# A change to a kernel

A Trainium2 kernel in raw Bass. Each change is traced through the code before it is run; then its result is given, and at the end why.

## The inputs

From the reference program:

~~~python
kernel_name = 'mk_seq_preln_d1_jaxref_r8_a20de1'
~~~

The reference program's inputs, by name, type and shape:

~~~text
L0_attn_x: float32 [8, 512, 128]
L0_attn_Wq: float32 [128, 128]
L0_attn_bq: float32 [128]
L0_attn_Wk: float32 [128, 128]
L0_attn_bk: float32 [128]
L0_attn_Wv: float32 [128, 128]
L0_attn_bv: float32 [128]
L0_attn_Wo: float32 [128, 128]
L0_attn_bo: float32 [128]
L0_ffn_Wqkv: float32 [6, 128, 3072]
L0_ffn_q_scale: float32 [6, 64]
L0_ffn_k_scale: float32 [6, 64]
L0_ffn_Wo: float32 [6, 1024, 128]
L0_ffn_ln_g: float32 [6, 128]
L0_ffn_ln_b: float32 [6, 128]
L0_ffn_W1: float32 [6, 128, 682]
L0_ffn_b1: float32 [6, 682]
L0_ffn_W2: float32 [6, 341, 128]
L0_ffn_b2: float32 [6, 128]
~~~

## The kernel

This version passes the check below. Parts that the changes do not touch are left out, as marked.

~~~python
from contextlib import ExitStack
import numpy as np
import concourse.bass as bass
from concourse import mybir
F32 = mybir.dt.float32
BF16 = mybir.dt.bfloat16
F32R = mybir.dt.float32r
ACT = mybir.ActivationFunctionType
ALU = mybir.AluOpType
AX = mybir.AxisListType.X
P = 128
NSEQ, SEQ, DIM = 8, 512, 128
TOK = NSEQ * SEQ
# ... lines 14 to 16 left out
GROUPS = HEADS * PADH // P
HPG = P // PADH
# ... lines 19 to 23 left out
N_PROBS = 8
# ... lines 25 to 30 left out
DEPTH, HD, WIN = 6, 64, 32
INNER = HEADS * HD
PAIRS = HEADS // 2
HALF_HD = HD // 2
QHEADS = P // HALF_HD
QUADS = HEADS // QHEADS
TOKS = SEQ // 2
STEPS = 2 * QUADS
BLK = 2 * WIN
KEYS = BLK + WIN
NBLK = SEQ // BLK
NB = TOKS // BLK
QK_SCALE = 8.0
DIM_INNER = int(DIM * 4 * 2 / 3)
CHUNKS = [(c, min(P, DIM_INNER - c)) for c in range(0, DIM_INNER, P)]
NC = len(CHUNKS)
MASKED = 1e30
# ... lines 48 to 59 stand in the diff
        wk = sb("s1_wk", [P, GROUPS * P])
        wv = sb("s1_wv", [P, GROUPS * P])
        wo = sb("s1_wo", [P, GROUPS, DIM])
        bq = sb("s1_bq", [P, GROUPS])
        bk = sb("s1_bk", [P, GROUPS])
        bv = sb("s1_bv", [P, GROUPS * P])
        bo = sb("s1_bo", [P, 1])
        mean_w = sb("s1_mean_w", [P, P])
        eps = sb("s1_eps", [P, 1])
        ident = sb("s1_ident", [P, P])
        ident_b = sb("s1_ident_b", [P, P], BF16)
        causal = sb("s1_causal", [P, P])
# ... lines 72 to 77 left out
        q_t = sb("s1_q", [P, SEQ])
        q_split = sb("s1_q_split", [P, SEQ], F32R)
        k_raw = sb("s1_k_raw", [P, SEQ])
        k_t = sb("s1_k", [P, 2, GROUPS, SEQ], F32R)
        q_diag = sb("s1_q_diag", [P, 2, HEADS, SEQ], F32R)
        v = sb("s1_v", [P, 2, QB, GROUPS * P])
        neg_max = sb("s1_neg_max", [P, UNITS])
        den = sb("s1_den", [P, UNITS])
        rden = sb("s1_rden", [P, UNITS])
        probs = sb("s1_probs", [P, N_PROBS, SEQ])
        probs_t = sb("s1_probs_t", [P, 2, HPG, QB, P])
        y_t = sb("s1_y", [P, GROUPS, SEQ])
# ... lines 90 to 96 stand in the diff
                 (bv[:, :], d["a_bv"].partition_broadcast(P)), (bo[:, :], d["a_bo"]),
                 (ident[:, :], d["c_ident"]), (causal[:, :], d["c_causal"]), (own_rows[:, :], d["c_own_rows"])]
        n_loaded = 16 * len(loads)
        block = st.enter_context(nc.Block())
        def seq_of(t, s):
            return t[:, bass.ds(s * SEQ, SEQ)]
        def sequences(eng, prepare, unit, finish):
            def units(s, par, first=False, last=False):
                for t in range(UNITS):
                    unit(s, par, t, first, last)
            prepare(0, 0, 0)
            units(0, 0, first=True)
            with eng.Fori(0, NSEQ // 2 - 1) as pair:
                units(pair * 2 + 1, 1)
                units(pair * 2 + 2, 0)
            units(NSEQ - 1, 1, last=True)
# ... lines 113 to 115 left out
        def event(s, par, t, kind, first):
# ... lines 117 to 119 left out
            if n or i < 0 or g >= GROUPS or i % 3 != kind:
                return None
            return (s, par, g) if early else (s + 1, 1 - par, g)
        def behind(s, par, t, lag, first):
            u = t - lag
            if u >= UNITS or (u < 0 and first):
                return None
            return (s, par, u) if u >= 0 else (s - 1, 1 - par, UNITS + u)
        def on_vector(u):
            return u % HPG == 0
        def pt(u):
            return S["pt_vector"] if on_vector(u) else S["pt_scalar"]
        def pt_count(s, u):
            if on_vector(u):
                return s * SETS + (u // HPG + 1)
            return s * (SETS * (HPG - 1)) + (u // HPG * (HPG - 1) + u % HPG)
        @block.sync
        def _(sp):
# ... lines 138 to 143 stand in the diff
            pool.memset(eps[:, :], EPS).then_inc(S["const_ready"], 1)
            def normalise(s, u):
                n = P * (UNIT_LIST[u][1] + 1)
                pool.wait_ge(S["rden_done"], s * UNITS + (u + 1))
                row = probs[:, u % N_PROBS, 0:n]
                nc.gpsimd.tensor_tensor(row, row, rden[:, u:u + 1].to_broadcast([P, n]), ALU.mult)\
                  .then_inc(S["probs_done"], 1)
            def diag(s, par, h):
                pool.wait_ge(S["q_split"], s * GROUPS + (h // HPG + 1))
                rows = own_rows[:, h % HPG:h % HPG + 1].to_broadcast([P, SEQ])
                nc.gpsimd.tensor_tensor(q_diag[:, par, h, :], q_split[:, :].bitcast(F32), rows, ALU.mult)\
# ... lines 155 to 159 left out
            def unit(s, par, t, first, last):
                if t < UNITS:
                    normalise(s, t)
                if t < UNITS and not last:
# ... lines 164 to 168 left out
        def copy_out(eng_wait, copy, s, u, first):
            nb, of_set = UNIT_LIST[u][1] + 1, u // HPG
            eng_wait(S["tr_done"], s * UNITS + (u + 1))
            if not (first and of_set < 2):
                eng_wait(S["pv_done"], s * SETS + (of_set - 1))
# ... lines 174 to 176 left out
        def _(act):
# ... lines 178 to 186 left out
            def keys(s, par, g):
                wait(act, S["k_split"], s * GROUPS + g)
                act.wait_ge(S["proj_done"], s * PROJECTIONS + (3 * g + 2))
                for dst in (k_raw[:, :], k_t[:, par, g, :]):
                    last = nc.scalar.activation(dst, proj_bank[:, :], ACT.Identity, bias=bk[:, g:g + 1])
                last.then_inc(S["k_ready"], 1)
# ... lines 193 to 201 left out
            def unit(s, par, t, first, last):
# ... lines 203 to 208 left out
                if t < UNITS:
# ... lines 210 to 213 left out
                    nc.scalar.activation(probs[:, t % N_PROBS, 0:n], score_bank[t % 4][:, 0:n], ACT.Exp, scale=-1.0,
                                         bias=neg_max[:, t:t + 1], accum_out=den[:, t:t + 1]).then_inc(S["exp_done"], 1)
                of = behind(s, par, t, PV_LAG + 1, first)
                if of and (of[2] + 1) % (QB * HPG) == 0:
                    g = of[2] // (QB * HPG)
                    act.wait_ge(S["pv_done"], of[0] * SETS + (of[2] + 1) // HPG)
                    if g == 0 and not first:
                        act.wait_ge(S["wo_done"], of[0])
                    nc.scalar.activation(y_t[:, g, :], y_bank[:, :], ACT.Copy).then_inc(S["y_ready"], 1)
# ... lines 223 to 227 left out
                if t < UNITS and not last:
# ... lines 229 to 237 left out
        def _(dve):
# ... lines 239 to 245 left out
            def divide(k, dst):
                dve.wait_ge(S["ln_rstd"], k + 1)
                nc.vector.tensor_tensor(dst, xc[:, :], rstd[:, :], ALU.mult).then_inc(S["ln_xn"], 1)
            def queries(s, g):
# ... lines 250 to 253 left out
                for dst in (q_t[:, :], q_split[:, :]):
                    last = nc.vector.tensor_scalar(dst, proj_bank[:, :], bq[:, g:g + 1], -float(HD1) ** -0.5,
                                                   ALU.add, ALU.mult)
                last.then_inc(S["q_ready"], 1)
            def query_rest(s, g):
                dve.wait_ge(S["q_ready"], s * GROUPS + (g + 1))
                rows = slice(2 * PADH, 3 * PADH)
                nc.vector.tensor_tensor(q_split[rows, :], q_t[rows, :], q_split[rows, :].bitcast(F32), ALU.subtract)\
                  .then_inc(S["q_split"], 1)
            def key_rest(s, par, g):
                dve.wait_ge(S["k_ready"], s * GROUPS + (g + 1))
                rows = slice(PADH, 2 * PADH)
                nc.vector.tensor_tensor(k_t[rows, par, g, :], k_raw[rows, :], k_t[rows, par, g, :].bitcast(F32),
                                        ALU.subtract).then_inc(S["k_split"], 1)
            def values(s, par, b):
                dve.wait_ge(S["proj_done"], s * PROJECTIONS + (3 * b + 3))
                nc.vector.tensor_tensor(v[:, par, b, :], proj_bank[:, :], bv[:, :], ALU.add).then_inc(S["v_ready"], 1)
            def diag(s, par, h):
                dve.wait_ge(S["q_split"], s * GROUPS + (h // HPG + 1))
                nc.vector.tensor_scalar(q_diag[:, par, h, :], q_split[:, :].bitcast(F32),
                                        own_rows[:, h % HPG:h % HPG + 1], None, ALU.mult)\
                  .then_inc(S["diag_vector"], 1)
            def residual(s):
                dve.wait_ge(S["wo_done"], s + 1)
                nc.vector.scalar_tensor_tensor(seq_of(res_sb, s), proj_bank[:, :], bo[:, 0:1], seq_of(res_sb, s),
                                               ALU.add, ALU.add).then_inc(S["res_done"], 1)
            def prepare(s, par, k):
                centre(k, seq_of(res_sb, s))
# ... lines 282 to 288 left out
            def finish(s, k):
                residual(s)
                dve.wait_ge(S["res_done"], s + 1)
                centre(k, seq_of(res_sb, s))
                divide(k, seq_of(u_sb, s))
            def unit(s, par, t, first, last):
                if t < UNITS:
                    n = P * (UNIT_LIST[t][1] + 1)
                    dve.wait_ge(S["score_done"], s * UNITS + (t + 1))
                    nc.vector.tensor_reduce(neg_max[:, t:t + 1], score_bank[t % 4][:, 0:n], AX, ALU.min)\
# ... lines 299 to 307 left out
                if t < UNITS and not first:
                    if t == WO_AT:
                        residual(s - 1)
                    if t == RES_LN_AT:
                        dve.wait_ge(S["res_done"], s)
                        centre(2 * s, seq_of(res_sb, s - 1))
                    if t == RES_LN_AT + 5:
                        divide(2 * s, seq_of(u_sb, s - 1))
                if t < UNITS and not last:
                    if t == X_LN_AT:
                        dve.wait_ge(S["others_loaded"], 16)
                        centre(2 * s + 1, seq_of(res_sb, s + 1))
# ... lines 320 to 339 left out
        def _(pe):
# ... lines 341 to 363 left out
            def output(s):
                pe.wait_ge(S["y_ready"], s * GROUPS + GROUPS)
                for g in range(GROUPS):
                    last = nc.tensor.matmul(proj_bank[:, :], wo[:, g, :], y_t[:, g, :],
                                            start=(g == 0), stop=(g == GROUPS - 1))
                last.then_inc(S["wo_done"], 1)
            def prepare(s, par, k):
                mean(seq_of(res_sb, s))
# ... lines 372 to 375 left out
            def finish(s, k):
                output(s)
                pe.wait_ge(S["res_done"], s + 1)
                mean(seq_of(res_sb, s))
                var(k)
                pe.wait_ge(S["ln_xn"], k + 1)
            def unit(s, par, t, first, last):
                if t < UNITS:
# ... lines 384 to 391 left out
                    nc.tensor.matmul(score_bank[t % 4][:, 0:n], q_diag[:, par, g * HPG + i, b * P:(b + 1) * P],
                                     k_t[:, par, g, 0:n], start=True, stop=False, skip_group_check=True)
                    nc.tensor.matmul(score_bank[t % 4][:, n - P:n], ident_b[:, :], causal_b[:, :],
                                     start=False, stop=True, skip_group_check=True).then_inc(S["score_done"], 1)
# ... lines 396 to 408 left out
                if of and (of[2] + 1) % HPG == 0:
# ... lines 410 to 416 left out
                    if b == 0 and not (first and g == 0):
                        pe.wait_ge(S["y_ready"], us * GROUPS + g)
                    for kb in range(b + 1):
                        for i in range(HPG):
                            done = nc.tensor.matmul(
# ... lines 422 to 424 left out
                                start=(kb == 0), stop=(kb == b), tile_position=(0, PADH * i))
                    done.then_inc(S["pv_done"], 1)
                if t < UNITS and not first:
                    if t == WO_AT:
                        output(s - 1)
                    if t == RES_LN_AT:
                        pe.wait_ge(S["res_done"], s)
                        mean(seq_of(res_sb, s - 1))
                    if t == RES_LN_AT + 3:
                        var(2 * s)
                if t < UNITS and not last:
                    if t == X_LN_AT:
# ... lines 437 to 441 left out
                        mean(seq_of(res_sb, s + 1))
# ... lines 443 to 447 left out
                    of = event(s, par, t, KEYS_OF, first)
                    if of:
                        keys(of[0], of[2])
                    of = event(s, par, t, VALUES, first)
                    if of:
                        values(of[0], of[2])
            sequences(pe, prepare, unit, finish)
V_UNITS = [(half, j) for half in range(2) for j in range(NBLK)]
V_PER_STEP = len(V_UNITS) // STEPS
LAG_MIX, LAG_NORM, LAG_SCORE, LAG_VALUE = 1, 2, 3, 4
WO_STEP = LAG_VALUE
# ... lines 459 to 465 stand in the diff
        def sem(name):
            return st.enter_context(nc.semaphore(name))
        proj_ps = st.enter_context(nc.psum_tensor("s2_proj", [P, 2, 2, TOKS], F32))
        bank = [st.enter_context(nc.psum_tensor(f"s2_bank{i}", [P, 512], F32)) for i in range(2, 8)]
        ss_bank, score_bank, v_bank, y_bank = bank[0], bank[1:3], bank[3:5], bank[5]
        up_bank = [tuple(proj_ps[:, i, :, :].rearrange("p a t -> p (a t)") for i in range(2)),
                   (v_bank[0][:, :], v_bank[1][:, :]), (score_bank[0][:, :], score_bank[1][:, :])]
        w_high = sb("s2_w_high", [P, QUADS * 4 * P + INNER], F32R)
        w_rest = sb("s2_w_rest", [P, QUADS * 4 * P + INNER], F32R)
        wqk = [w[:, 0:QUADS * 4 * P].rearrange("p (a b n) -> p a b n", a=QUADS, b=4) for w in (w_high, w_rest)]
        wv = [w[:, QUADS * 4 * P:] for w in (w_high, w_rest)]
# ... lines 477 to 485 left out
        ident_b = sb("s2_ident_b", [P, P], BF16)
        band_b = sb("s2_band_b", [P, 2, NB * KEYS], BF16)
        same_head = sb("s2_same_head", [P, P])
        mean_w = sb("s2_mean_w", [P, P])
        eps = sb("s2_eps", [P, 1])
        ln_shift = sb("s2_ln_shift", [P, 1])
        xs_raw = sb("s2_xs_raw", [P, WIN + SEQ])
        xs_high = sb("s2_xs_high", [P, WIN + SEQ], F32R)
        xs_rest = sb("s2_xs_rest", [P, WIN + SEQ], F32R)
        v = sb("s2_v", [P, 2, NBLK, INNER // 2])
        sq = sb("s2_sq", [P, 2, 2, TOKS])
# ... lines 497 to 502 stand in the diff
        rden = sb("s2_rden", [P, 2, 2, NB])
        probs = sb("s2_probs", [P, 2, 2, NB, KEYS])
        probs_t = sb("s2_probs_t", [P, 2, NB, 2, BLK])
        y_t = sb("s2_y", [P, PAIRS, SEQ])
        w_raw = y_t[:, :, :].rearrange("p a t -> p (a t)")[:, 0:QUADS * 4 * P + INNER]
        xf = sb("s2_xf", [P, SEQ])
        xc = sb("s2_xc", [P, SEQ])
        rstd = sb("s2_rstd", [P, SEQ])
        xa = sb("s2_xa", [P, TOK])
        v_flat = v[:, :, :, :].rearrange("p a b n -> p (a b n)")
        gate = [v_flat[:, c * SEQ:(c + 1) * SEQ] for c in range(NC)]
        hid = [[v_flat[:, c * SEQ:(c + 1) * SEQ] for c in range((par + 1) * NC, (par + 2) * NC)] for par in range(2)]
        names = ("const_in consts cast zeroed attn_w ffn_w tables w_high w_rest xs_in xs_high xs_rest proj_done sq_done sqadd_done prod_done "
# ... lines 516 to 524 stand in the diff
        def steps(eng, l, body):
            for p in range(STEPS):
                body(l, 0, p, True)
            with eng.Fori(1, NSEQ) as s:
                for p in range(STEPS):
                    body(l, s, p, False)
            for p in range(WO_STEP + 1):
                body(l, NSEQ, p, False)
        def live(s, p, lag, first):
            if first:
                return p >= lag
            return p < lag if isinstance(s, int) else True
        def step_no(l, s, p):
            return l * (NSEQ * STEPS) + s * STEPS + p
        def place(p, lag):
            m = (p - lag) % STEPS
            return m // 2, m % 2, m % 2
        @block.sync
        def _(sp):
            sp.dma_start(ident[:, :], d["c_ident"]).then_inc(S["const_in"], 16)
            sp.dma_start(by_sin[:, :, :, :].rearrange("p a b t -> p (a b t)")[:, 0:2 * NB * KEYS], d["c_band"])\
              .then_inc(S["const_in"], 16)
            sp.dma_start(same_head[:, :], d["c_same_head"]).then_inc(S["const_in"], 16)
            sp.wait_ge(S["zeroed"], 3)
            def layer(l, first):
                def of_layer(name):
                    a = d[name]
                    return (a[0:1] if first else a[bass.ds(l, 1)]).rearrange("o p n -> (o p) n")
                if not first:
                    sp.wait_ge(S["attn_res"], l * NSEQ)
                for dst, src in ((w_raw[:, 0:QUADS * 4 * P], of_layer("f_wqk")),
                                 (w_raw[:, QUADS * 4 * P:], of_layer("f_wv")),
                                 (wo[:, :, :].rearrange("p a n -> p (a n)"), of_layer("f_wo")),
                                 (qk_scale[:, :], of_layer("f_qk_scale")),
                                 (rot_cos[:, :, 0, :], d["c_cos"]), (rot_sin[:, :, 0, :], d["c_sin"])):
                    sp.dma_start(dst, src).then_inc(S["attn_w"], 16)
                def shifted(s):
                    at = s * SEQ if isinstance(s, int) else sp.snap(s * SEQ)
                    if not isinstance(s, int):
                        sp.wait_ge(S["xs_rest"], l * NSEQ + s)
                    sp.dma_start(xs_raw[0:64, WIN:WIN + SEQ], u_sb[0:64, bass.ds(at, SEQ)]).then_inc(S["xs_in"], 16)
                    sp.dma_start(xs_raw[64:128, WIN + 1:WIN + SEQ], u_sb[64:128, bass.ds(at, SEQ - 1)])\
                      .then_inc(S["xs_in"], 16)
                def shifted_ffn(s):
                    at = s * SEQ if isinstance(s, int) else sp.snap(s * SEQ)
                    sp.wait_ge(S["attn_res"], l * NSEQ + s + 1)
                    sp.dma_start(xf[0:64, :], u_sb[0:64, bass.ds(at, SEQ)]).then_inc(S["xf_in"], 16)
                    sp.dma_start(xf[64:128, 1:SEQ], u_sb[64:128, bass.ds(at, SEQ - 1)]).then_inc(S["xf_in"], 16)
                if not first:
                    sp.wait_ge(S["ffn_res"], (l - 1) * NSEQ + 1)
                shifted(0)
                if not first:
                    sp.wait_ge(S["ffn_res"], l * NSEQ)
                for dst, src in ((w1[:, :], of_layer("f_w1")),
# ... lines 579 to 600 stand in the diff
                eng_wait(S["pv_done"], m)
            for h in range(2):
                eng_wait(S["tr_done"], 2 * m + (h + 1))
                copy(probs_t[0:KEYS, h, :, :, :].rearrange("p b h q -> p (b h q)"), score_bank[h][0:KEYS, :])\
                    .then_inc(S["pt_done"], 1)
        @block.gpsimd
        def _(pool):
            pool.memset(xs_raw[:, 0:WIN + 1], 0.0).then_inc(S["zeroed"], 1)
            pool.memset(xf[:, 0:1], 0.0).then_inc(S["zeroed"], 1)
            pool.memset(qk[:, :, :, :, 0:WIN].rearrange("p a i c t -> p (a i c) t"), 0.0).then_inc(S["zeroed"], 1)
            pool.memset(mean_w[:, :], 1.0 / DIM).then_inc(S["consts"], 1)
            pool.memset(eps[:, :], EPS).then_inc(S["consts"], 1)
            pool.memset(ln_shift[:, :], 0.5 * float(np.log(LN_SCALE))).then_inc(S["consts"], 1)
            pool.wait_ge(S["consts"], 3)
            def step(l, s, p, first):
                n = step_no(l, s, p)
                def rotate(half):
                    par = place(p, LAG_MIX)[2]
                    nc.gpsimd.tensor_tensor(rotated[:, par, :, half, :], rotated[:, par, :, half, :],
                                            by_sin[:, :, 1 - half, :], (ALU.subtract, ALU.add)[half])\
                      .then_inc(S["add_done"], 1)
                def normalise(h):
                    m, par = n - LAG_SCORE, place(p, LAG_SCORE)[2]
                    pool.wait_ge(S["rden_done"], 2 * m + (h + 1))
                    part = probs[:, par, h, :, :]
                    by = rden[:, par, h, :].unsqueeze(2).to_broadcast([P, NB, KEYS])
                    nc.gpsimd.tensor_tensor(part, part, by, ALU.mult).then_inc(S["probs_done"], 1)
                if p == 0 and live(s, p, 0, first):
# ... lines 629 to 631 left out
                if live(s, p, LAG_MIX, first):
                    m = n - LAG_MIX
                    pool.wait_ge(S["sq_done"], m + 1)
                    nc.gpsimd.tensor_tensor(sq[:, :, 0, :], sq[:, :, 0, :], sq[:, :, 1, :], ALU.add)\
# ... lines 636 to 639 left out
                if live(s, p, LAG_SCORE, first):
                    normalise(0)
                    normalise(1)
            def tables(l):
                pool.wait_ge(S["attn_w"], l * (16 * N_ATTN_DMA) + 16 * N_ATTN_DMA)
                for half in (1, 0):
                    for i in range(2):
                        by = qk_scale[:, 2 * i + half:2 * i + half + 1].to_broadcast([P, SEQ])
                        for t in (rot_cos, rot_sin):
                            nc.gpsimd.tensor_tensor(t[:, i, half, :], t[:, i, 0, :], by, ALU.mult)\
                              .then_inc(S["tables"], 1)
                    if half:
                        pool.wait_ge(S["tables"], l * 8 + 4)
            tables(0)
            if depth > 1:
                with pool.Fori(0, depth - 1) as l:
# ... lines 656 to 661 left out
            steps(pool, depth - 1, step)
        @block.scalar
        def _(act):
            act.wait_ge(S["consts"], 3)
            def v_unit(l, s, p, i):
                q = p * V_PER_STEP + i
                half, j = V_UNITS[q]
                act.wait_ge(S["v_mm"], (l * NSEQ + s) * len(V_UNITS) + (q + 1))
                nc.scalar.activation(v[0:KEYS, half, j, :], v_bank[i][0:KEYS, :], ACT.Copy).then_inc(S["v_done"], 1)
# ... lines 671 to 678 left out
            def step(l, s, p, first):
                n = step_no(l, s, p)
                full = live(s, p, 0, first)
# ... lines 682 to 685 left out
                if live(s, p, LAG_VALUE, first) and p > 0:
# ... lines 687 to 694 left out
                if live(s, p, LAG_NORM, first):
                    m, par = n - LAG_NORM, place(p, LAG_NORM)[2]
# ... lines 697 to 706 left out
                if live(s, p, LAG_SCORE, first):
                    m, par = n - LAG_SCORE, place(p, LAG_SCORE)[2]
                    if not (first and p < LAG_SCORE + 2):
                        act.wait_ge(S["tr_done"], 2 * m - 2)
                    for h in range(2):
                        act.wait_ge(S["max_done"], 2 * m + (h + 1))
                        for b in range(NB):
                            last = nc.scalar.activation(probs[:, par, h, b, :],
                                                        score_bank[h][:, b * KEYS:(b + 1) * KEYS], ACT.Exp,
                                                        scale=-1.0, bias=neg_max[:, par, h, b:b + 1],
                                                        accum_out=den[:, par, h, b:b + 1])
                        last.then_inc(S["exp_done"], 1)
# ... lines 719 to 728 left out
                if live(s, p, LAG_VALUE, first):
                    m = n - LAG_VALUE
                    quad, half, _ = place(p, LAG_VALUE)
                    act.wait_ge(S["pv_done"], m + 1)
                    if p == LAG_VALUE and not first:
                        act.wait_ge(S["wo_done"], l * NSEQ + s)
                    nc.scalar.activation(y_t[:, 2 * quad:2 * quad + 2, half * TOKS:(half + 1) * TOKS],
# ... lines 736 to 744 left out
            with act.Fori(0, depth) as l:
# ... lines 746 to 754 left out
                with act.Fori(4, NSEQ) as s:
                    ffn_gate(l * NSEQ + s)
        @block.vector
        def _(dve):
            dve.wait_ge(S["const_in"], 48)
            nc.vector.tensor_copy(ident_b[:, :], ident[:, :]).then_inc(S["cast"], 1)
            nc.vector.tensor_copy(band_b[:, :, :].rearrange("p a k -> p (a k)"),
                                  by_sin[:, :, :, :].rearrange("p a b t -> p (a b t)")[:, 0:2 * NB * KEYS])\
# ... lines 763 to 768 left out
            def divide(l, s):
                f = l * NSEQ + s
                dve.wait_ge(S["f_rstd"], f + 1)
                nc.vector.tensor_tensor(xc[:, :], xc[:, :], rstd[:, :], ALU.mult).then_inc(S["f_xn"], 1)
            def scale_shift(l, s):
# ... lines 774 to 776 left out
                nc.vector.tensor_scalar(seq_of(xa, s), xc[:, :], ln_g, ln_b, ALU.mult, ALU.add).then_inc(S["f_xa"], 1)
            def ffn_hidden(f, par):
                for c, (_, m) in enumerate(CHUNKS):
                    dve.wait_ge(S["f_gate"], f * NC + (c + 1))
                    nc.vector.scalar_tensor_tensor(hid[par][c][0:m, :], up_bank[c][0][0:m, :], vec[0:m, 2 + c:3 + c],
                                                   gate[c][0:m, :], ALU.add, ALU.mult).then_inc(S["f_hid"], 1)
            def step(l, s, p, first):
                n = step_no(l, s, p)
                ln = live(s, p, 0, first) and not first
                if ln and p == LN_STEP + 1:
                    centre(l * NSEQ + s - 1)
                norm, score = live(s, p, LAG_NORM, first), live(s, p, LAG_SCORE, first)
                def least(h):
                    m, par = n - LAG_SCORE, place(p, LAG_SCORE)[2]
                    dve.wait_ge(S["score_done"], 2 * m + (h + 1))
                    nc.vector.tensor_reduce(neg_max[:, par, h, :],
                                            score_bank[h][:, 0:NB * KEYS].rearrange("p (b k) -> p b k", k=KEYS),
                                            AX, ALU.min).then_inc(S["max_done"], 1)
                def inverse_sum(h):
                    m, par = n - LAG_SCORE, place(p, LAG_SCORE)[2]
                    dve.wait_ge(S["exp_done"], 2 * m + (h + 1))
                    nc.vector.reciprocal(rden[:, par, h, :], den[:, par, h, :]).then_inc(S["rden_done"], 1)
                if score:
                    least(0)
                if norm:
                    m = n - LAG_NORM
# ... lines 803 to 809 stand in the diff
                if ln and p == LN_STEP + 2:
                    divide(l, s - 1)
                if score:
                    inverse_sum(0)
                if ln and p == LN_STEP + 2:
                    scale_shift(l, s - 1)
                if score:
                    inverse_sum(1)
                if live(s, p, LAG_MIX, first):
                    m, par = n - LAG_MIX, place(p, LAG_MIX)[2]
                    dve.wait_ge(S["ss_done"], m + 1)
                    if not (first and p < LAG_MIX + 2):
                        dve.wait_ge(S["norm_done"], m - 1)
                    nc.vector.tensor_scalar(inv_norm[:, par, :, :].rearrange("p a t -> p (a t)"), ss_bank[:, :],
                                            NORM_FLOOR, None, ALU.max).then_inc(S["guard_done"], 1)
                if live(s, p, 0, first) and p == STEPS - 1:
                    copy_out(dve.wait_ge, nc.vector.tensor_copy, n + 1, 0, False)
                if live(s, p, 0, first):
                    _, half, par = place(p, 0)
                    toks = slice(half * TOKS, (half + 1) * TOKS)
                    dve.wait_ge(S["sq_done"], n + 1)
                    if not (first and p < 2):
                        dve.wait_ge(S["norm_done"], n - 1)
                    nc.vector.tensor_tensor(rotated[:, par, :, :, :], proj_ps[:, :, :, :], rot_cos[:, :, :, toks],
                                            ALU.mult).then_inc(S["prod_done"], 1)
                    if not (first and p == 0):
                        dve.wait_ge(S["add_done"], 2 * n)
                    nc.vector.tensor_tensor(by_sin[:, :, :, :], proj_ps[:, :, :, :], rot_sin[:, :, :, toks],
                                            ALU.mult).then_inc(S["prod_done"], 1)
                if s is NSEQ and p == WO_STEP:
                    ffn_hidden(l * NSEQ, 0)
                if not first and p == WO_STEP:
                    r = l * NSEQ + s
                    dve.wait_ge(S["wo_done"], r)
                    nc.vector.tensor_tensor(seq_of(u_sb, s - 1), y_bank[:, :], seq_of(u_sb, s - 1), ALU.add)\
                      .then_inc(S["attn_res"], 1)
            def ffn_add(f, s):
                dve.wait_ge(S["f_down"], f + 1)
                nc.vector.scalar_tensor_tensor(seq_of(u_sb, s), y_bank[:, :], b2, seq_of(u_sb, s),
                                               ALU.add, ALU.add).then_inc(S["ffn_res"], 1)
# ... lines 850 to 853 left out
            with dve.Fori(0, depth) as l:
# ... lines 855 to 858 left out
                centre(l * NSEQ + NSEQ - 1)
                ffn_hidden(l * NSEQ + 2, 0)
                ffn_add(l * NSEQ + 1, 1)
                divide(l, NSEQ - 1)
                scale_shift(l, NSEQ - 1)
                ffn_hidden(l * NSEQ + 3, 1)
                ffn_add(l * NSEQ + 2, 2)
                with dve.Fori(2, NSEQ // 2) as s2:
                    for par in range(2):
                        f = l * NSEQ + s2 * 2 + par
                        ffn_hidden(f, par)
# ... lines 870 to 876 stand in the diff
            pe.wait_ge(S["consts"], 3)
            pe.wait_ge(S["cast"], 2)
            def v_unit(l, s, p, i, first):
                q = p * V_PER_STEP + i
                half, j = V_UNITS[q]
                if not (first and p == 0):
                    pe.wait_ge(S["v_done"], (l * NSEQ + s) * len(V_UNITS) + (q - V_PER_STEP + 1))
                toks, cols = slice(j * BLK, j * BLK + KEYS), slice(half * (INNER // 2), (half + 1) * (INNER // 2))
                out_ps = v_bank[i][0:KEYS, :]
                nc.tensor.matmul(out_ps, xs_high[:, toks], wv[0][:, cols], start=True, stop=False)
                nc.tensor.matmul(out_ps, xs_high[:, toks], wv[1][:, cols], start=False, stop=False)
                nc.tensor.matmul(out_ps, xs_rest[:, toks], wv[0][:, cols], start=False, stop=True)\
# ... lines 889 to 896 left out
            def ffn_up(f, s, c):
                at, m = CHUNKS[c]
                for i in range(2):
                    last = nc.tensor.matmul(up_bank[c][i][0:m, :], w1[:, i * DIM_INNER + at:i * DIM_INNER + at + m],
                                            seq_of(xa, s), start=True, stop=True)
                last.then_inc(S["f_up"], 1)
            def step(l, s, p, first):
                n = step_no(l, s, p)
                full = live(s, p, 0, first)
                if full and p > 0:
                    v_unit(l, s, p, 0, first)
# ... lines 908 to 932 stand in the diff
                if full:
                    v_unit(l, s, p, 1, first)
                if live(s, p, LAG_MIX, first):
                    m = n - LAG_MIX
                    pe.wait_ge(S["sqadd_done"], m + 1)
                    if not (first and p == LAG_MIX):
                        pe.wait_ge(S["guard_done"], m)
                    if full and not first and p == LN_STEP + 1:
                        pe.wait_ge(S["f_xc"], l * NSEQ + s)
                    if full and not first and p == LN_STEP + 2:
                        pe.wait_ge(S["f_log"], l * NSEQ + s)
                    for i in range(2):
                        last = nc.tensor.matmul(ss_bank[:, i * TOKS:(i + 1) * TOKS], same_head[:, :],
                                                sq[:, i, 0, :], start=True, stop=True)
                    last.then_inc(S["ss_done"], 1)
                if full:
                    if not (first and p == 0):
                        pe.wait_ge(S["prod_done"], 2 * n)
                    quad, half, _ = place(p, 0)
                    at = WIN + half * TOKS
                    for i in range(2):
                        for c in range(2):
                            w = [part[:, quad, 2 * i + c, :] for part in wqk]
                            nc.tensor.matmul(proj_ps[:, i, c, :], w[0], xs_high[:, at:at + TOKS], start=True, stop=False)
                            nc.tensor.matmul(proj_ps[:, i, c, :], w[0], xs_rest[:, at:at + TOKS], start=False, stop=False)
                            last = nc.tensor.matmul(proj_ps[:, i, c, :], w[1], xs_high[:, at:at + TOKS],
                                                    start=False, stop=True)
                    last.then_inc(S["proj_done"], 1)
                def values():
                    if live(s, p, LAG_VALUE, first):
                        m = n - LAG_VALUE
                        quad, half, _ = place(p, LAG_VALUE)
                        of = l * NSEQ + s - (1 if p < LAG_VALUE else 0)
                        cols = quad // 2
                        pe.wait_ge(S["pt_done"], 2 * m + 2)
                        pe.wait_ge(S["v_done"], of * len(V_UNITS) + (cols * NBLK + (half + 1) * NB))
                        if p == WO_STEP and not first:
                            pe.wait_ge(S["attn_res"], l * NSEQ + s)
                        elif not (first and p == LAG_VALUE):
                            pe.wait_ge(S["y_done"], m)
                        for pair in range(2):
                            for b in range(NB):
                                for h in range(2):
                                    at = (((quad % 2) * 2 + pair) * 2 + h) * HD
                                    to = pair * TOKS + b * BLK
                                    last = nc.tensor.matmul(
                                        y_bank[HD * h:HD * (h + 1), to:to + BLK],
                                        v[0:KEYS, cols, half * NB + b, at:at + HD],
                                        probs_t[0:KEYS, pair, b, h, :], start=True, stop=True, tile_position=(0, HD * h))
                        last.then_inc(S["pv_done"], 1)
                def transposes():
                    if live(s, p, LAG_SCORE, first):
                        m, par = n - LAG_SCORE, place(p, LAG_SCORE)[2]
                        for h in range(2):
                            pe.wait_ge(S["probs_done"], 2 * m + (h + 1))
                            for b in range(NB):
                                last = nc.tensor.transpose(score_bank[h][0:KEYS, b * P:(b + 1) * P], probs[:, par, h, b, :],
                                                           ident[:, :])
                            last.then_inc(S["tr_done"], 1)
                if not first and p == WO_STEP:
                    if s is NSEQ:
                        ffn_up(l * NSEQ, 0, 2)
                    pe.wait_ge(S["y_done"], step_no(l, s, 0))
                    for a in range(PAIRS):
                        last = nc.tensor.matmul(y_bank[:, :], wo[:, a, :], y_t[:, a, :],
                                                start=(a == 0), stop=(a == PAIRS - 1))
                    last.then_inc(S["wo_done"], 1)
# ... lines 1000 to 1015 left out
            def ffn_down(f, par, first=False):
                if first:
                    pe.wait_ge(S["attn_res"], f + NSEQ)
                else:
                    pe.wait_ge(S["ffn_res"], f)
                for c, (_, m) in enumerate(CHUNKS):
                    pe.wait_ge(S["f_hid"], f * NC + (c + 1))
                    last = nc.tensor.matmul(y_bank[:, :], w2[0:m, c, :], hid[par][c][0:m, :],
                                            start=(c == 0), stop=(c == NC - 1))
                last.then_inc(S["f_down"], 1)
# ... lines 1026 to 1031 left out
            with pe.Fori(0, depth) as l:
                pe.wait_ge(S["attn_w"], l * (16 * N_ATTN_DMA) + 16 * N_ATTN_DMA)
                pe.wait_ge(S["w_rest"], l + 1)
                steps(pe, l, step)
                f = l * NSEQ + NSEQ - 1
                ffn_step(l * NSEQ + 1, 1, 1, True)
                ffn_mean(f)
                ffn_step(l * NSEQ + 2, 2, 0)
                ffn_var(f)
                ffn_step(l * NSEQ + 3, 3, 1)
                with pe.Fori(2, NSEQ // 2) as s2:
                    for par in range(2):
                        ffn_step(l * NSEQ + s2 * 2 + par, s2 * 2 + par, par)
# ... lines 1045 to 1054 stand in the diff
    inv_freq = (f32(1.0) / np.power(f32(10000.0), half / f32(HD))).astype(f32)
    t = np.arange(SEQ, dtype=f32)
    angle = (t[:, None] * inv_freq[None, :]).astype(f32).astype(np.float64)
    base = ((half + f32(0.4 * HD)) / f32(1.4 * HD)).astype(f32)
    power = ((t - SEQ // 2) / f32(WIN // 2)).astype(f32)
    scale = np.power(base[None, :].astype(np.float64), power[:, None].astype(np.float64))
    cos, sin = np.cos(angle), np.sin(angle)
    def table(a):
        return np.concatenate([a.T] * QHEADS, axis=0)
    rot_cos = np.stack([-QK_SCALE * table(cos * scale), table(cos / scale)], axis=1).astype(f32)
    rot_sin = np.stack([-QK_SCALE * table(sin * scale), table(sin / scale)], axis=1).astype(f32)
    causal = np.where(np.arange(P)[None, :] > np.arange(P)[:, None], f32(MASKED), f32(0))
    q, k = np.arange(BLK)[:, None], np.arange(KEYS)[None, :]
    band = np.where((k >= q) & (k <= q + WIN), f32(0), f32(MASKED))
    band = np.tile(band[None, :, None, None, :], (2, 1, 2, NB, 1))
    band[:, :, 0, 0, :WIN] = MASKED
    heads = np.arange(P) // HALF_HD
    return {
        "c_ident": np.eye(P, dtype=f32), "c_causal": causal.astype(f32),
        "c_band": band.reshape(P, 2 * NB * KEYS).astype(f32), "c_cos": rot_cos, "c_sin": rot_sin,
# ... lines 1075 to 1078 left out
def lay_out(i):
# ... lines 1080 to 1087 left out
    qkv = np.asarray(i["L0_ffn_Wqkv"]).reshape(DEPTH, DIM, 3, QUADS, QHEADS, 2, HALF_HD)
    qk_all = qkv[:, :, 0:2].transpose(0, 1, 3, 2, 5, 4, 6)
    q_scale, k_scale = np.asarray(i["L0_ffn_q_scale"]), np.asarray(i["L0_ffn_k_scale"])
    def four(s, half):
        return np.tile(s[:, half * HALF_HD:(half + 1) * HALF_HD], (1, QHEADS))
# ... lines 1093 to 1095 left out
    arrays = {
        "x": np.asarray(i["L0_attn_x"]).reshape(TOK, DIM).T,
# ... lines 1098 to 1106 left out
        "f_qk_scale": np.stack([four(s, half) for s in (q_scale, k_scale) for half in range(2)], axis=2),
# ... lines 1108 to 1114 left out
def kernel(**inputs):
# ... lines 1116 to 1119 left out
    d = {k: nc.dram_tensor(k, a.shape, mybir.dt.from_np(a.dtype), kind="ExternalInput").ap() for k, a in arrays.items()}
    out = nc.dram_tensor("out", (P, TOK), F32, kind="ExternalOutput").ap()
# ... lines 1122 to 1124 left out
~~~

## The check

Each version is built for the chip and then run in the instruction-level simulator with its race detector on. The run must end, and the outputs must be finite and agree with the reference within bounds. A version can fail by a data race, a semaphore race, a deadlock, NaN or inf, wrong values, a read of memory that it has not written, or a refusal by the build. The simulator fills memory that was never written with NaN and refuses most reads of bytes that still belong to an earlier tile.

## Change 1, to the kernel above

~~~diff
--- before.py
+++ after.py
@@ -48,12 +48,13 @@
 def wait(eng, sem, value):
     if not (isinstance(value, int) and value <= 0):
         eng.wait_ge(sem, value)
-def build_stage1(nc, d, res_sb, u_sb):
+def build_stage1(nc, d, kept, u_sb):
     with ExitStack() as st:
         def sb(name, shape, dt=F32):
             return st.enter_context(nc.sbuf_tensor(name, shape, dt))
         def sem(name):
             return st.enter_context(nc.semaphore(name))
+        res_sb = sb("s1_res", [P, TOK])
         bank = [st.enter_context(nc.psum_tensor(f"s1_bank{i}", [P, 512], F32)) for i in range(8)]
         proj_bank, y_bank, tr_bank, score_bank = bank[0], bank[1], bank[2:4], bank[4:8]
         wq = sb("s1_wq", [P, GROUPS * P])
@@ -90,7 +91,7 @@
         names = ("loaded others_loaded const_ready mask_ready ln_mean ln_xc ln_sq ln_var ln_log ln_rstd ln_xn proj_done q_ready "
                  "q_split k_ready k_split "
                  "v_ready diag_vector diag_pool score_done max_done exp_done rden_done probs_done tr_done pt_vector pt_scalar "
-                 "pv_done y_ready wo_done res_done").split()
+                 "pv_done y_ready wo_done res_done kept").split()
         S = {n: sem("s1_" + n) for n in names}
         loads = [(res_sb[:, 0:SEQ], d["x"][:, 0:SEQ]), (wq[:, :], d["a_wq"]), (wk[:, :], d["a_wk"]), (wv[:, :], d["a_wv"]),
                  (wo[:, :, :], d["a_wo"]), (bq[:, :], d["a_bq"]), (bk[:, :], d["a_bk"]),
@@ -138,6 +139,10 @@
             for dst, src in loads:
                 sp.dma_start(dst, src).then_inc(S["loaded"], 16)
             sp.dma_start(res_sb[:, SEQ:], d["x"][:, SEQ:]).then_inc(S["others_loaded"], 16)
+            for s in range(NSEQ):
+                sp.wait_ge(S["res_done"], s + 1)
+                sp.dma_start(kept[:, s * SEQ:(s + 1) * SEQ], res_sb[:, s * SEQ:(s + 1) * SEQ]).then_inc(S["kept"], 16)
+            sp.wait_ge(S["kept"], 16 * NSEQ)
         @block.gpsimd
         def _(pool):
             pool.memset(mean_w[:, :], 1.0 / DIM).then_inc(S["const_ready"], 1)
@@ -459,7 +464,7 @@
 LN_STEP = WO_STEP + 1
 LN_SCALE = 2.0 ** 16
 NORM_FLOOR = 1e-24
-def build_stage2(nc, d, res_sb, u_sb, out, depth):
+def build_stage2(nc, d, kept, u_sb, out, depth):
     with ExitStack() as st:
         def sb(name, shape, dt=F32):
             return st.enter_context(nc.sbuf_tensor(name, shape, dt))
@@ -497,6 +502,7 @@
         by_sin = sb("s2_by_sin", [P, 2, 2, TOKS])
         rotated = sb("s2_rotated", [P, 2, 2, 2, TOKS])
         inv_norm = sb("s2_inv_norm", [P, 2, 2, TOKS])
+        normed = sb("s2_normed", [P, 2, 2, 2, TOKS])
         qk = sb("s2_qk", [P, 2, 2, 2, WIN + SEQ])
         neg_max = sb("s2_neg_max", [P, 2, 2, NB])
         den = sb("s2_den", [P, 2, 2, NB])
@@ -516,9 +522,11 @@
                  "add_done ss_done guard_done log_done inv_done norm_done score_done max_done exp_done "
                  "rden_done probs_done tr_done pt_done v_mm v_done pv_done y_done wo_done attn_res "
                  "xf_in f_mean f_xc f_sq f_var f_log f_rstd f_xn f_xa f_up f_gate f_hid f_down ffn_res "
-                 "sum_done stored").split()
+                     "placed_even placed_odd kept_in sum_done stored").split()
         S = {n: sem("s2_" + n) for n in names}
         N_ATTN_DMA, N_FFN_DMA = 6, 3
+        PLACED = ("placed_even", "placed_odd")
+        N_PLACE = 16 * 2 * QHEADS
         block = st.enter_context(nc.Block())
         def seq_of(t, s):
             return t[:, bass.ds(s * SEQ, SEQ)]
@@ -579,22 +587,50 @@
                                  (w2[:, :, :].rearrange("p a n -> p (a n)"), of_layer("f_w2")),
                                  (vec[:, :], of_layer("f_vec"))):
                     sp.dma_start(dst, src).then_inc(S["ffn_w"], 16)
-                with sp.Fori(1, NSEQ) as s:
-                    shifted(s)
-                    shifted_ffn(s - 1)
+                def place_step(s, p, first):
+                    if not live(s, p, LAG_NORM, first):
+                        return
+                    m = step_no(l, s, p) - LAG_NORM
+                    quad, toks, par = place(p, LAG_NORM)
+                    at = WIN + toks * TOKS
+                    sp.wait_ge(S["norm_done"], m + 1)
+                    if not (first and p < LAG_NORM + 4):
+                        sp.wait_ge(S["score_done"], 2 * m - 4)
+                    for c in range(2):
+                        for head in range(QHEADS):
+                            row = HD * (head % 2) + HALF_HD * c
+                            sp.dma_start(qk[row:row + HALF_HD, quad % 2, :, head // 2, at:at + TOKS],
+                                         normed[HALF_HD * head:HALF_HD * (head + 1), par, :, c, :])\
+                              .then_inc(S[PLACED[par]], 16)
+                def sequence(s, first, last):
+                    for p in range(STEPS):
+                        place_step(s, p, first)
+                        if p == 2 and not last:
+                            shifted(s + 1)
+                        if p == WO_STEP + 1 and not first:
+                            shifted_ffn(s - 1)
+                sequence(0, True, False)
+                with sp.Fori(1, NSEQ - 1) as s:
+                    sequence(s, False, False)
+                sequence(NSEQ - 1, False, True)
+                for p in range(LAG_NORM):
+                    place_step(NSEQ, p, False)
                 shifted_ffn(NSEQ - 1)
             layer(0, True)
             if depth > 1:
                 with sp.Fori(1, depth) as l:
                     layer(l, False)
+            sp.wait_ge(S["attn_res"], depth * NSEQ)
+            sp.dma_start(y_t[:, :, :].rearrange("p a t -> p (a t)"), kept).then_inc(S["kept_in"], 16)
             sp.wait_ge(S["sum_done"], 1)
-            sp.dma_start(out, res_sb[:, :]).then_inc(S["stored"], 16)
+            sp.dma_start(out, u_sb[:, :]).then_inc(S["stored"], 16)
             sp.wait_ge(S["stored"], 16)
         def write_qk(p):
-            quad, toks, par = place(p, LAG_NORM)
-            at = WIN + toks * TOKS
+            par = place(p, LAG_NORM)[2]
             by = inv_norm[:, par, :, :].unsqueeze(2).to_broadcast([P, 2, 2, TOKS])
-            return nc.vector.tensor_tensor(qk[:, quad % 2, :, :, at:at + TOKS], rotated[:, par, :, :, :], by, ALU.mult)
+            return nc.vector.tensor_tensor(normed[:, par, :, :, :], rotated[:, par, :, :, :], by, ALU.mult)
+        def placed(l, s, p, lag):
+            return (l * (NSEQ * STEPS // 2) + s * (STEPS // 2) + ((p - lag) // 2 + 1)) * N_PLACE
         def copy_out(eng_wait, copy, n, p, first):
             m = n - LAG_VALUE
             if not (first and p == LAG_VALUE):
@@ -803,7 +839,7 @@
                     dve.wait_ge(S["inv_done"], m + 1)
                     dve.wait_ge(S["add_done"], 2 * m + 2)
                     if not (first and p < LAG_NORM + 2):
-                        dve.wait_ge(S["score_done"], 2 * m - 2)
+                        dve.wait_ge(S[PLACED[p % 2]], placed(l, s, p, LAG_NORM + 2))
                     write_qk(p).then_inc(S["norm_done"], 1)
                 if score:
                     least(1)
@@ -870,7 +906,9 @@
                         ffn_add(f - 1, s2 * 2 + par - 1)
                 ffn_add(l * NSEQ + NSEQ - 1, NSEQ - 1)
             dve.wait_ge(S["ffn_res"], depth * NSEQ)
-            nc.vector.tensor_tensor(res_sb[:, :], res_sb[:, :], u_sb[:, :], ALU.add).then_inc(S["sum_done"], 1)
+            dve.wait_ge(S["kept_in"], 16)
+            nc.vector.tensor_tensor(u_sb[:, :], y_t[:, :, :].rearrange("p a t -> p (a t)"), u_sb[:, :], ALU.add)\
+              .then_inc(S["sum_done"], 1)
         @block.tensor
         def _(pe):
             pe.wait_ge(S["const_in"], 48)
@@ -908,25 +946,22 @@
                 if live(s, p, LAG_SCORE, first):
                     m = n - LAG_SCORE
                     quad, half, par = place(p, LAG_SCORE)
-                    pe.wait_ge(S["norm_done"], m + 1)
-                    if not (first and p == LAG_SCORE):
-                        pe.wait_ge(S["pt_done"], 2 * m)
+                    pe.wait_ge(S[PLACED[par]], placed(l, s, p, LAG_SCORE))
                     for h in range(2):
+                        if not (first and p == LAG_SCORE):
+                            pe.wait_ge(S["pt_done"], 2 * m + (h - 1))
                         nc.tensor.matmul(score_bank[h][:, 0:NB * KEYS], ident_b[:, :], band_b[:, half, :],
                                          start=True, stop=False, skip_group_check=True)
-                    for b in range(NB):
-                        at = half * TOKS + b * BLK
-                        for c in range(2):
+                        for b in range(NB):
+                            at = half * TOKS + b * BLK
                             for i in range(2):
-                                for h in range(2):
-                                    rows = slice((2 * h + i) * HALF_HD, (2 * h + i + 1) * HALF_HD)
-                                    last = nc.tensor.matmul(
-                                        score_bank[h][HD * i:HD * (i + 1), b * KEYS:(b + 1) * KEYS],
-                                        qk[rows, quad % 2, 0, c, WIN + at:WIN + at + BLK],
-                                        qk[rows, quad % 2, 1, c, at:at + KEYS], start=False, stop=(b == NB - 1 and c == 1),
-                                        skip_group_check=True, tile_position=((2 * h + i) * HALF_HD, HD * i))
-                                    if b == NB - 1 and c == 1 and i == 1:
-                                        last.then_inc(S["score_done"], 1)
+                                rows = slice(HD * i, HD * (i + 1))
+                                last = nc.tensor.matmul(
+                                    score_bank[h][rows, b * KEYS:(b + 1) * KEYS],
+                                    qk[rows, quad % 2, 0, h, WIN + at:WIN + at + BLK],
+                                    qk[rows, quad % 2, 1, h, at:at + KEYS], start=False, stop=(b == NB - 1),
+                                    skip_group_check=True, tile_position=(HD * i, HD * i))
+                        last.then_inc(S["score_done"], 1)
                 if full and p == 0:
                     pe.wait_ge(S["xs_rest"], l * NSEQ + s + 1)
                     v_unit(l, s, p, 0, first)
@@ -1045,10 +1080,10 @@
                 ffn_down(l * NSEQ + NSEQ - 1, 1)
 def program(nc, d, out, depth=DEPTH):
     with ExitStack() as ctx:
-        res_sb = ctx.enter_context(nc.sbuf_tensor("res", [P, TOK], F32))
+        kept = nc.dram_tensor("kept", (P, TOK), F32, kind="Internal").ap()
         u_sb = ctx.enter_context(nc.sbuf_tensor("u", [P, TOK], F32))
-        build_stage1(nc, d, res_sb, u_sb)
-        build_stage2(nc, d, res_sb, u_sb, out, depth)
+        build_stage1(nc, d, kept, u_sb)
+        build_stage2(nc, d, kept, u_sb, out, depth)
 def shape_constants():
     f32 = np.float32
     half = np.arange(0, HD, 2, dtype=f32)
~~~

### Trace

1. The hunks, in order.
 - Stage 1 signature and `res_sb = sb("s1_res", [P, TOK])`: the residual buffer (16 KiB per partition) becomes local to stage 1.
 - Stage 1 names: semaphore `kept`.
 - Stage 1 SP: eight DMAs from `res_sb` to DRAM `kept`, then a wait for 128.
 - Stage 2 signature, `normed` [P,2,2,2,TOKS] (8 KiB), semaphores `placed_even`, `placed_odd`, `kept_in`, and `N_PLACE`.
 - Stage 2 SP: `place_step`, `sequence`, a new loop split, the reload of `kept` into `y_t`, and the store from `u_sb`.
 - `write_qk` writes `normed`; the helper `placed` is added.
 - DVE: the norm step waits on PLACED instead of `score_done`; the final sum is y_t + u_sb.
 - PE: scores with K = 64, waits on PLACED, and a `pt_done` wait per bank.
 - `program`: `kept` is Internal DRAM.

2. Sizes. `v_bank[i][0:KEYS, :]` has 512 columns and receives INNER // 2 columns, so INNER = 1024, HEADS = 16, QUADS = 4, STEPS = 8, PAIRS = 8. NB = 4, KEYS = 96, TOKS = 256. Stage 1 keeps its SBUF total; stage 2 loses 16 KiB and gains 8 KiB. `y_t` flattened is 8 * 512 = 4096 columns, equal to TOK. No space or shape fault.

3. Can the copy to `kept` read a chunk before its last write, or outlive the buffer? `residual(s)` writes chunk s with `then_inc(S["res_done"], 1)`, and SP waits for `s + 1`; later `centre` calls use the chunk as a source. `sp.wait_ge(S["kept"], 16 * NSEQ)` asks for all 128 increments, so intermediate values are never relied on. This closes at that wait.

4. Is the reload of `y_t` ordered? SP waits for `attn_res` = depth*NSEQ, which DVE increments after `wo_done`, and the `wo` matmuls are the last attention reads of `y_t`. DVE waits for `kept_in` 16, which is one DMA's full count. Closed.

5. Head layout. Old rows were `(2 * h + i) * HALF_HD`, so head = 2h+i. The DMA puts head's half c at row 64*(head%2)+32c, pair index head//2. The new matmul reads rows 64i..64i+64 and index h: the same head, both halves. Source and destination are [32,2,256] each. The outputs of i = 0 and i = 1 occupy partitions 0-63 and 64-127 of one bank. The Trainium skill's PSUM page says collisions count per bank and 32-partition quadrant, so the two row tiles do not meet. Closed.

6. Can SP overwrite `qk` under a reader? For even m, columns 32..287 of the slot are rewritten; their old readers are m-4 and m-3 (the latter reads keys from column 256). The wait `2 * m - 4` means that scores through m-3 are done. For odd m the old reader is m-4. Closed.

7. Can two DMA groups share a PLACED count ambiguously? Within a layer, group m+2 follows DVE's write of `normed` for m+2, which waits for group m's full count; across layers DVE's `score_done` waits, which stand behind PE's PLACED waits, give the same order. Each group is 8 DMAs * 16 = 128 = N_PLACE. For m = n-3, `placed` gives m//2+1 groups, matching the parity counts. The DMA page's warning about two DMAs in flight on one semaphore is met, since every wait asks for a whole group and the next one starts later. Closed.

8. `pt_done` per bank: step m-1 copies bank 0 (count 2m-1), then bank 1 (2m), on one engine. `2 * m + (h - 1)` gives exactly those. Closed.

9. `shifted(1)` in `sequence(0, True, False)` has an integer s, so `if not isinstance(s, int):` skips the `xs_rest` wait. Is `xs_raw` overwritten while sequence 0 is still being cast? The call stands after `place_step(0, 2, True)`, which waits for `norm_done` 1; that norm follows the projection of m = 0, and PE waited for `xs_rest` 1 before it. Ordered transitively. Closed.

10. The same integer test matters in `live`: `return p < lag if isinstance(s, int) else True`. Which s does each SP call pass?
 - `sequence(0, True, False)`: first is True, so p >= 2; groups m = 0..5 are placed.
 - `sp.Fori(1, NSEQ - 1)`: s is a loop value for 1..6, so all p; groups 6..53 are placed.
 - `sequence(NSEQ - 1, False, True)`: s = 7 is a Python integer and first is False, so `live(7, p, 2, False)` is p < 2. Only p = 0 and 1 run, placing m = 54 and 55.
 - p = 2..7 return at `if not live(s, p, LAG_NORM, first): return`. Groups m = 56..61 are never issued.
 - `place_step(NSEQ, p, False)` for p = 0, 1 would place m = 62 and 63.
 The integer form was meant for the tail s = NSEQ. In the other engines `steps` covers s = 7 inside `eng.Fori(1, NSEQ)`, where s is not an integer.

11. Does another engine need m = 56? PE at l = 0, s = 7, p = 3 has m = 56 and par 0, and waits for `placed` = (28 + 0 + 1) * 128 = 3712 on `placed_even`. Even groups up to m = 54 number 28, giving 3584. The count stays short.

12. Can SP move on and supply it later? In sequence 7 it reaches p == 5 and calls `shifted_ffn(6)`, which waits for `attn_res` >= 7. DVE increments that to 7 at s = 7, p = 4. At p = 3 DVE first runs `least(0)` for m = 56, waiting for `score_done` 113, which PE would give after its blocked wait. SP waits on DVE, DVE on PE, PE on SP's missing DMAs. Even past `shifted_ffn`, SP would ask for `norm_done` 63, while DVE's norm of m = 58 needs group 56. The cycle is certain in layer 0, on every schedule.

13. Weighing. Buffer reuse, layout and counting all close. The omitted placements of m = 56..61 stop the run before any output exists. No earlier race was found in stage 1 or the first seven sequences, and no new operand looks illegal to the build. The forecast is a hang at the last sequence of the first layer, with PE waiting for `placed_even` 3712 at 3584.

Verdict before the run: it deadlocks (chance of passing: 3 in 100).

### Result

The version deadlocked.

~~~text
DeadlockException: Deadlock detected!
simulate(): machine quiescent with 16 timeline(s) still parked — deadlock:
  Core 0: DVE waits for PE, PE waits for SP, SP waits for DVE.
  The program has branches, so an instruction said to be still to come may never run.
  Core 0: DVE is stuck at I-10965 (TensorReduce, kernel.py:828): s2_score_done (Sem154) is 112 and must be >= 113. PE I-11489 (Matmult, kernel.py:959) adds 1 on each pass of its loop, and PE is stuck in that loop at I-12232; 31 more instructions would add to it.
  Core 0: PE is stuck at I-12232 (RegisterAlu, just before kernel.py:953): s2_placed_eve
~~~

## Trying a fix

Step 10 names the fault: `live` with the integer s = 7 drops groups 56 to 61. Steps 11 and 12 fit the message: DVE needs `s2_score_done` 113 at 112, and PE is stuck before line 953 on a name cut at `s2_placed_eve`; its values are not shown.

~~~diff
--- before.py
+++ after.py
@@ -589,5 +589,5 @@
                     sp.dma_start(dst, src).then_inc(S["ffn_w"], 16)
                 def place_step(s, p, first):
-                    if not live(s, p, LAG_NORM, first):
+                    if first and p < LAG_NORM:
                         return
                     m = step_no(l, s, p) - LAG_NORM
~~~

Sequence 7 now places all eight steps, groups 54 to 61; the tail call only covers p = 0 and 1, so groups 62 and 63 follow and each parity gets 32 groups per layer. Sequences 0 to 6 keep their calls. Waits, counts and space are unchanged. The layer boundary and the final `kept` reload have not run yet, but their waits close on recounting. The main risk is a hidden fault there or a wrong value. Chance of passing: 86 in 100.

The patched version passed the check.

The patched version passed, so all six layers and the reload of `kept` ran to the end with matching outputs; it was not run on a chip. The patch cures the fault: sequence 7 issues all eight of its groups. It adds no wait and gives up no part of the change. `shifted(1)` still skips its `xs_rest` wait, which the order in step 9 covers, partly through left-out lines.

## Why change 1 failed

The rule is `live`: `return p < lag if isinstance(s, int) else True`. It comes from the code. An integer `s` with `first` false means the drain tail, so the helper is right only where every full sequence after the first has a loop value for `s`.

Before the change SP made no call to `live`: it looped over `shifted` and `shifted_ffn`, and DVE wrote `qk` itself. DVE and PE reach sequence 7 inside `eng.Fori(1, NSEQ)`, where every p runs.

A chip would hang too: the code's counts cannot be met, and the Trainium skill's page on debugging hangs names unsatisfiable semaphore waits as a cause.

The trace in hindsight. Step 10 decided it, by asking which `s` each SP call gives to `live`; steps 11 and 12 turned the missing groups into an unmet count and a cycle of three engines. These three steps hold.

Step 9 rests partly on left-out lines: the readers of `xs_raw` are not all printed. Step 2 infers 16 heads from a bank width. The failing version stopped in layer 0, so the final reload of step 4 and the later layers first ran in the patched version, which passed.

To carry over. When one engine's loop is peeled so that a trip gets a Python integer index, check every helper that branches on `isinstance(s, int)`, and count that engine's increments in the peeled trip against what the other engines wait for.
